# A change to a kernel

A Trainium2 kernel in raw Bass. Each change is traced through the code before it is run; then its result is given, and at the end why.

## The inputs

From the reference program:

~~~python
kernel_name = 'mk_metaformer_d4_conv_nhwc384_r4_c60a18'
~~~

The reference program's inputs, by name, type and shape:

~~~text
x: float32 [16, 16, 16, 96]
L0_conv_Wqkv: float32 [96, 288]
L0_conv_bqkv: float32 [288]
L0_conv_Wm: float32 [96, 96]
L0_conv_bm: float32 [96]
L0_conv_rel_table: float32 [49, 3]
L0_ffn_W1: float32 [384, 96]
L0_ffn_b1: float32 [384]
L0_ffn_W2: float32 [96, 384]
L0_ffn_b2: float32 [96]
L1_conv_w_qkv: float32 [96, 288]
L1_conv_w_out: float32 [96, 96]
L1_conv_b_out: float32 [96]
L1_ffn_gate_w: float32 [96, 4]
L1_ffn_gate_b: float32 [4]
L1_ffn_w1: float32 [4, 96, 384]
L1_ffn_b1: float32 [4, 384]
L1_ffn_w2: float32 [4, 384, 96]
L1_ffn_b2: float32 [4, 96]
L2_conv_w_pw1: float32 [96, 192]
L2_conv_star_scale: float32 [1]
L2_conv_star_bias: float32 [1]
L2_conv_w1: float32 [2, 8, 24, 24]
L2_conv_b1: float32 [2, 8, 24]
L2_conv_w2: float32 [2, 8, 24, 24]
L2_conv_b2: float32 [2, 8, 24]
L2_conv_w_pw2: float32 [192, 96]
L2_ffn_gate_w: float32 [96, 4]
L2_ffn_gate_b: float32 [4]
L2_ffn_w1: float32 [4, 96, 384]
L2_ffn_b1: float32 [4, 384]
L2_ffn_w2: float32 [4, 384, 96]
L2_ffn_b2: float32 [4, 96]
L3_conv_pwconv1_w: float32 [96, 192]
L3_conv_act1_scale: float32 [1]
L3_conv_act1_bias: float32 [1]
L3_conv_fc1_w: float32 [96, 24]
L3_conv_mlp_scale: float32 [1]
L3_conv_mlp_bias: float32 [1]
L3_conv_fc2_w: float32 [24, 768]
L3_conv_complex_weights: float32 [14, 8, 4, 2]
L3_conv_pwconv2_w: float32 [192, 96]
L3_ffn_gate_w: float32 [96, 4]
L3_ffn_gate_b: float32 [4]
L3_ffn_w1: float32 [4, 96, 384]
L3_ffn_b1: float32 [4, 384]
L3_ffn_w2: float32 [4, 384, 96]
L3_ffn_b2: float32 [4, 96]
~~~

## The kernel

This version passes the check below. Parts that the changes do not touch are left out, as marked.

~~~python
import numpy as np
import concourse.bass as bass
from concourse import mybir
from contextlib import ExitStack
F32 = mybir.dt.float32
F32R = mybir.dt.float32r
ALU = mybir.AluOpType
ACT = mybir.ActivationFunctionType
AX = mybir.AxisListType
P = 128
IMGS, HW, C = 16, 16, 96
TOK = IMGS * HW * HW
TILES = TOK // P
GT = 4
GROUPS = TILES // GT
GTOK = GT * P
HEADS, DH = 3, 32
QSCALE = DH ** -0.5
HID, EXP = 384, 4
# ... lines 20 to 31 left out
FG = 5
# ... lines 33 to 36 left out
def program(nc, a, out):
    ctx = ExitStack()
    with ctx:
        def sb(name, shape, dt=F32):
            return ctx.enter_context(nc.sbuf_tensor(name, shape, dt))
        def sem(name):
            return ctx.enter_context(nc.semaphore(name))
        PS = ctx.enter_context(nc.psum_tensor("PS", [P, 8, 512], F32))
        def bank(i, n=512, rows=P):
            return PS[0:rows, i, 0:n]
        TB = bank(7, 512, C)
        GP = PS[:, 4, EXP * C:EXP * C + GT * 2 * EXP]
        X = sb("X", [P, TILES * C])
        ident = sb("ident", [P, P])
# ... lines 51 to 64 left out
        onesf = sb("onesf", [P, P])
# ... lines 66 to 69 left out
        BI = sb("BI", [P, HEADS, 32])
        bm0 = sb("bm0", [P, 32])
        bm1 = sb("bm1", [P, 32])
        qT = sb("qT", [P, GTOK])
        V = sb("V", [P, GT, C])
        SC = sb("SC", [P, GT * HEADS * 64])
        mx = sb("mx", [P, HEADS * GT])
        PF = sb("PF", [P, HEADS, GT, P])
        PT = sb("PT", [P, HEADS, GTOK])
        sm = sb("sm", [P, HEADS * GT])
        rc = sb("rc", [P, HEADS * GT])
        OT = sb("OT", [C + 1, GTOK])
# ... lines 82 to 88 left out
        gsum2 = sb("gsum2", [P, 8])
        sg2 = sb("sg2", [P, CH * C])
        gmean = sb("gmean", [P, 16])
# ... lines 92 to 116 left out
        H = [sb(f"H{i}", [P, CK, GTOK]) for i in range(2)]
# ... lines 118 to 137 left out
        BL, BK, BR = 8, 24, 32
# ... lines 139 to 141 left out
        hflat = [H[i][:, :, :].rearrange("p a b -> p (a b)") for i in range(2)]
        WID = (2 * P, MED)
        R, HH = ([hflat[0][:, o:o + GT * w].rearrange("p (t m) -> p t m", t=GT) for w in WID] for o in (0, 1024))
        XP = [hflat[0][:, o:o + 1152].rearrange("p (c i r n) -> p c i r n", c=2, i=2, r=2) for o in (2048, 3200)]
        O1 = hflat[0][:, 4352:4352 + 1152].rearrange("p (q n) -> p q n", q=4)
        Z = hflat[1][:, 4608:4608 + 1152].rearrange("p (c i r n) -> p c i r n", c=2, i=2, r=2)
        CL = hflat[1][:, 0:1152].rearrange("p (c n) -> p c n", c=2)
        ZX = hflat[1][:, 1152:2304].rearrange("p (c n) -> p c n", c=2)
        XF = [hflat[0][0:C, o:o + 1024].rearrange("p (c r i f) -> p c r i f", c=2, r=2, i=2) for o in (2048, 3200)]
        HA = hflat[0][:, 4352:4352 + GT * MED].rearrange("p (t m) -> p t m", t=GT)
# ... lines 152 to 162 stand in the diff
        RB = sb("RB", [112, 3, 2 * HF])
        CW = Y2[0:NF].rearrange("p t c -> p (t c)")[:, 0:8 * HF]
        CWS = sb("CWS", [P, 8 * HF], F32R)
        fc1 = sb("fc1", [C, 24])
        fc2 = sb("fc2", [24, NF * MED])
# ... lines 168 to 182 left out
        ms_p, ms_v, ones_v, split_v = (sem(n) for n in ("ms_p", "ms_v", "ones_v", "split_v"))
        bias_pe, bias_v = sem("bias_pe"), sem("bias_v")
        wt_pe, wt_v, wm_s = sem("wt_pe"), sem("wt_v"), sem("wm_s")
        st_v, ag_p, xn_p = (sem(n) for n in ("st_v", "ag_p", "xn_p"))
        tp_pe, hi_a, lo_v, xt_used = (sem(n) for n in ("tp_pe", "hi_a", "lo_v", "xt_used"))
        xu = [sem(f"x_updated{i}") for i in range(8)]
        q_pe, k_pe, q_a, k_a, v_a, s_pe, sc_r, sc_a, mx_v, sub_v, exp_a = (
            sem(n) for n in ("q_pe", "k_pe", "q_a", "k_a", "v_a", "s_pe", "sc_r", "sc_a", "mx_v", "sub_v", "exp_a"))
        ptp_pe, pt_a, pt_v, tr_v, pv_pe, sum_v, rcp_v, nrm_v, ot_a, wo_pe = (
            sem(n) for n in ("ptp_pe", "pt_a", "pt_v", "tr_v", "pv_pe", "sum_v", "rcp_v", "nrm_v", "ot_a", "wo_pe"))
        ft_pe, fh_a, fl_v, fu_pe, y1_a, ab_v, gm1_v, gm2_v, g1_pe, g2_pe = (
            sem(n) for n in ("ft_pe", "fh_a", "fl_v", "fu_pe", "y1_a", "ab_v", "gm1_v", "gm2_v", "g1_pe", "g2_pe"))
        qs1_v, qs2_v = sem("qs1_v"), sem("qs2_v")
        fst_v, fag_p, fxn_p = (sem(n) for n in ("fst_v", "fag_p", "fxn_p"))
# ... lines 197 to 222 left out
        def xg(g):
            return X[:, ds(g * (GT * C), GT * C)]
# ... lines 225 to 232 left out
        def has(g, n, least=0, most=GROUPS - 1):
            return not isinstance(g, int) or least <= g + n <= most
        HALF = (slice(0, P // 2), slice(P // 2, P))
        def after(eng, s, value):
            if not (isinstance(value, int) and value <= 0):
# ... lines 238 to 244 stand in the diff
        def moe_walk(eng, body):
            walk(eng, body, -1, 1, 4, GROUPS - 1)
        def mixer_walk(eng, body, first):
            walk(eng, body, first, 1, 4, GROUPS)
        def opening(g):
            return isinstance(g, int) and g == -1
        def closing(g, phase):
            return isinstance(g, int) and g == GROUPS - 1 and phase < 7
# ... lines 253 to 265 left out
        def _(sp):
            with nc.allow_non_contiguous_dma(reason="small weights"):
# ... lines 268 to 296 left out
                for _ in range(1):
# ... lines 298 to 302 left out
                        sp.dma_start(B2[x][:].rearrange("p e d -> p (e d)"),
                                     a[nx + "_b2"].rearrange("e d -> (e d)").partition_broadcast(P))\
                            .then_inc(wmoe, 16)
                        sp.dma_start(M2[x][:], a[nx + "_w2"].rearrange("e (c p) d -> p (e c) d", p=P)).then_inc(wmoe, 16)
                    sp.dma_start(tie[:], a["k_tie"]).then_inc(wfft, 16)
# ... lines 308 to 314 stand in the diff
                            sp.dma_start(PWr[l][:].rearrange("i (b k) -> i b k", b=BL)[:, :, 0:BK],
                                         a[f"{nc_}_{w}"].rearrange("i (b k) -> i b k", b=BL)).then_inc(wfft, 16)
                            for b in range(4):
                                sp.dma_start(PO[l][b * BR:b * BR + BK, :, :],
# ... lines 319 to 326 left out
                    for k in range(2):
                        for r in range(2):
                            for h in range(2):
                                rows = slice(64 * h + BR * k, 64 * h + BR * k + BK)
# ... lines 331 to 336 left out
                    for k in range(2):
                        for r in range(2):
                            for o in range(2):
                                rows, cols = (slice(64 * x + BR * k, 64 * x + BR * k + BK) for x in (r, o))
# ... lines 341 to 350 left out
                sp.wait_ge(wt_v, 7)
# ... lines 352 to 365 left out
            for g in range(GROUPS):
                sp.wait_ge(xu[7], g + 1)
                sp.dma_start(out[g * GTOK:(g + 1) * GTOK, :].rearrange("(i p) c -> p i c", p=P),
                             X[:, g * GT * C:(g + 1) * GT * C].rearrange("p (i c) -> p i c", c=C)).then_inc(stored, 16)
            sp.wait_ge(stored, 16 * GROUPS)
        @block.gpsimd
        def _(pool):
            pool.memset(half[:], -0.5).then_inc(ms_p, 1)
            pool.memset(euler[:], EULER).then_inc(ms_p, 1)
            pool.memset(quarter[:], 0.25).then_inc(ms_p, 1)
            pool.wait_ge(ms_p, 3)
            def normalise(m, eps, n, have, part, x, xn, turned, done):
                def rows(v):
# ... lines 379 to 383 left out
                pool.tensor_tensor(m2[:, 0:n], stats[:, 0:n, 2], stats[:, 0:n, 5], ALU.add).then_inc(part, 1)
# ... lines 385 to 387 left out
                pool.tensor_scalar(m2[:, 0:n], m2[:, 0:n], 1.0 / C, eps, ALU.mult, ALU.add).then_inc(part, 1)
                pool.wait_ge(part, 6 * m + 2)
                pool.tensor_tensor(ve[:, 0:n], mdif[:, 0:n], quarter[:, 0:n], ALU.mult).then_inc(part, 1)
                after(pool, turned, m)
                pool.tensor_tensor(xn, x, rows(mean), ALU.subtract).then_inc(part, 1)
                pool.wait_ge(part, 6 * m + 3)
                pool.tensor_tensor(ve[:, 0:n], ve[:, 0:n], m2[:, 0:n], ALU.add).then_inc(part, 1)
# ... lines 395 to 397 left out
                pool.tensor_tensor(xn, xn, rows(rs), ALU.mult).then_inc(done, 1)
# ... lines 399 to 406 left out
            def moe(phase, k, e):
                def body(g, p):
# ... lines 409 to 411 left out
                    if has(g, 0):
                        pool.wait_ge(gate_v, NGV * b + NGV)
                        after(pool, xu[phase], g)
                        pool.tensor_tensor(GB, G[:].unsqueeze(3).to_broadcast([P, GT, EXP, C]),
                                           B2[e][:].unsqueeze(1).to_broadcast([P, GT, EXP, C]), ALU.mult).then_inc(gb_p, 1)
                        pool.wait_ge(gb_p, n + 1)
                        pool.tensor_tensor(GB[:, :, 0:2, :], GB[:, :, 0:2, :], GB[:, :, 2:4, :], ALU.add).then_inc(gb_p, 1)
                        pool.wait_ge(gb_p, n + 2)
                        pool.tensor_tensor(GB[:, :, 0, :], GB[:, :, 0, :], GB[:, :, 1, :], ALU.add).then_inc(gb_p, 1)
# ... lines 421 to 424 left out
                    if has(g, 0):
# ... lines 426 to 428 left out
                        pool.tensor_tensor(x, x, GB[:, :, 0, :], ALU.add).then_inc(xu[phase], 1)
                moe_walk(pool, body)
            def mixer2(g, p):
                if has(g, 3, 2, PREPS[4]):
                    prep(4, 3, g + 3)
                if has(g, 0):
                    after(pool, o_v, 2 * g)
                    for c in range(2):
                        pool.wait_ge(z_a, 4 * g + 2 * c + 2)
                        pool.tensor_tensor(ZX[:, c, :], Z[:, c].rearrange("p i r n -> p (i r n)"),
                                           XP[p][:, c].rearrange("p i r n -> p (i r n)"), ALU.add).then_inc(zx_p, 1)
            def mixer3(g, p):
                def sums(order):
                    for n in order:
# ... lines 443 to 446 left out
                        for r in range(2):
                            ins = pool.tensor_tensor(o[:, :, r, :], MA[:, j, r, :].rearrange("p (e n) -> p e n", e=2),
                                                     MB[:, j, 1 - r, :].rearrange("p (e n) -> p e n", e=2), ALU.add)
# ... lines 450 to 452 left out
                if has(g, 3, 2, PREPS[6]):
                    prep(6, 5, g + 3)
                if has(g, 0):
                    sums((2, 3))
# ... lines 457 to 465 stand in the diff
            pool.memset(PWr[0][:], 0.0).then_inc(ms_p, 1)
            pool.memset(PF[:], 0.0).then_inc(ms_p, 1)
            attention(0, 0)
            for q in range(FG):
                normalise(q, EPS_T, FT, fst_v, fag_p, X[:, q * FT * C:(q + 1) * FT * C], FX, ft_pe, fxn_p)
# ... lines 471 to 480 left out
        def _(act):
            with nc.allow_non_contiguous_dma(reason="small weights"):
                act.dma_start(ident[:], a["k_ident"]).then_inc(watt, 16)
                act.dma_start(raw[0:C, 0:3 * C], a["L0_conv_Wqkv"]).then_inc(watt, 16)
                act.wait_ge(ms_v, 1)
# ... lines 486 to 495 left out
            def prep_hi(m, p, ups=None):
# ... lines 497 to 501 left out
                act.activation(XH[p][0:C, :], TB, ACT.Copy).then_inc(hi_a, 1)
# ... lines 503 to 506 left out
            def attention(phase, ka):
                bs = 32 if ka == 0 else 64
                def body(g, p):
# ... lines 510 to 512 left out
                    if has(g, 0) and ka == 1:
                        after(act, pv_pe, n)
                        for h in range(HEADS):
                            act.wait_ge(ptp_pe, 3 * g + h + 1)
                            act.activation(PT[:, h, :], bank(h), ACT.Copy).then_inc(pt_a, 1)
                    if has(g, 1):
                        act.wait_ge(sub_v, n + 2)
                        act.activation(SC[:, 0:GT * HEADS * bs], SC[:, 0:GT * HEADS * bs], ACT.Exp).then_inc(exp_a, 1)
# ... lines 521 to 539 stand in the diff
            prep_hi(0, 0)
            prep_hi(1, 1)
            attention(0, 0)
            for q in range(-1, FG):
                if 0 <= q + 1 < FG:
# ... lines 545 to 552 left out
                if 0 <= q + 1 < FG:
                    for c in range(CH):
                        act.wait_ge(cl_v, 3 * (q + 1) + c + 1)
                        after(act, fd_pe, 2 * (q + 1))
                        act.activation(YH[:, c, :], Y1[(q + 1) % 2][:, c, :], ACT.Gelu, scale=qs[:, 0:1]).then_inc(ge_a, 1)
# ... lines 558 to 560 left out
            def moe(phase, k, e):
                def gelus(b, p, lo, hi):
                    for c in GELUS[lo:hi]:
                        act.wait_ge(up_pe, CK * b + c + 1)
                        after(act, dn_pe, 4 * b - 4)
                        act.activation(H[p][:, c, :], bank(UB[c]), ACT.Gelu, bias=B1[e][:, c:c + 1]).then_inc(gelu_a, 1)
# ... lines 567 to 589 left out
            def mix_relu(kc, k, g):
# ... lines 591 to 594 left out
                for i in range(2):
                    if i == 1:
                        act.wait_ge(xt_used, 8 * k + g + 2)
                    ts = slice(2 * i, 2 * i + 2)
                    act.activation(R[kc][:, ts, :], bank(h_bank(kc, g, i), 2 * WID[kc]).rearrange("p (t m) -> p t m", t=2), ACT.Relu)\
                       .then_inc(r_a, 1)
            def mix_star(g, i):
                ts = slice(2 * i, 2 * i + 2)
                act.wait_ge(r_a, 2 * (8 + g + 1) + i + 1)
                act.activation(R[1][:, ts, :], R[1][:, ts, :], ACT.Square).then_inc(sq_a, 1)
# ... lines 605 to 608 left out
            def mix_square(g):
                for i in range(2):
                    ts = slice(2 * i, 2 * i + 2)
                    act.wait_ge(r_a, 2 * (g + 1) + i + 1)
                    act.activation(R[0][:, ts, :], R[0][:, ts, :], ACT.Square).then_inc(sq2_a, 1)
            def mix_spectrum(g, p):
                for n, j in enumerate(BY_IMAGE):
# ... lines 616 to 618 left out
                    act.activation(XP[1 - p][:, c, i, :, :], bank(dft_bank(g, j), 2 * FR).rearrange("p (r n) -> p r n", r=2), ACT.Copy,
                                   scale=SBc[0][:, 0:1]).then_inc(dc_a, 1)
# ... lines 621 to 628 left out
            def mix_out(kc, g):
# ... lines 630 to 632 left out
                act.activation(PF3, PS[:, PBK, 0:4 * C].rearrange("p (i n) -> p i n", i=2), ACT.Copy).then_inc(ps_a, 2)
# ... lines 634 to 672 left out
            def complex_weights():
                for j in range(4):
                    act.wait_ge(cw_pe, j + 1)
                    act.activation(CW[:, 2 * j * HF:2 * (j + 1) * HF], bank(CWB[j], 2 * HF, NF), ACT.Copy,
                                   scale=-1.0 if j == 3 else 1.0).then_inc(cw_a, 1)
# ... lines 678 to 703 left out
        def _(dve):
            for i in range(3):
                dve.memset(GBr[i][:, EXP:], 0.0)
            dve.memset(raw[C:P, :], 0.0).then_inc(ms_v, 1)
            def halves(hi, lo, src, count):
                dve.tensor_copy(hi, src).then_inc(split_v, 1)
                dve.wait_ge(split_v, count + 1)
                dve.tensor_tensor(lo, src, hi.bitcast(F32), ALU.subtract).then_inc(split_v, 1)
            def prep_stats(m, n, prev, this):
                if isinstance(n, int) and n >= GROUPS:
                    dve.wait_ge(this, n - GROUPS + 1)
# ... lines 715 to 723 left out
            def prep_lo(m, p, pool=None):
                dve.wait_ge(hi_a, m + 1)
                dve.tensor_tensor(XL[p][0:C, :], TB, XH[p][0:C, :].bitcast(F32), ALU.subtract).then_inc(lo_v, 1)
                if pool is not None:
                    after(dve, f1_pe, pool - 1)
                    dve.tensor_reduce(pl[:, p, :], TB.rearrange("p (i n) -> p i n", i=2), AX.X, ALU.add).then_inc(pool_v, 1)
# ... lines 730 to 736 left out
            def ffn_lo(q):
                dve.wait_ge(fh_a, q + 1)
                dve.tensor_tensor(FL[0:C, :].rearrange("p (u n) -> p u n", u=2), PS[0:C, FT_BANKS[min(q, 1)], 0:3 * P],
                                  FH[0:C, :].bitcast(F32).rearrange("p (u n) -> p u n", u=2), ALU.subtract)\
                   .then_inc(fl_v, 1)
            def first_max(q, j):
                dve.wait_ge(y1_a, 6 * q + j + 1)
                dve.tensor_reduce(am[:, 0, j:j + 1], Y1[q % 2][:, j // 2, (j % 2) * 3 * P:(j % 2 + 1) * 3 * P],
                                  AX.X, ALU.max, apply_absolute_value=True).then_inc(ab_v, 1)
            def attention(phase, ka, prev):
                bs = 32 if ka == 0 else 64
                scv = SC[:, 0:GT * HEADS * bs].rearrange("p (u j) -> p u j", j=bs)
                sct = SC[:, 0:GT * HEADS * bs].rearrange("p (t h j) -> p t h j", t=GT, h=HEADS)
                scu = SC[:, 0:GT * HEADS * bs].rearrange("p (a v j) -> p a v j", a=2, j=bs)
                S = scores(ka).rearrange("p u t h j -> p u (t h) j")
                upd = xu[phase]
                def body(g, p):
                    n, m = 8 * ka + g, 8 * ka + g
                    if has(g, 3, 2, PREPS[phase]):
                        prep_stats(m + 3, g + 3, prev, upd)
                    if has(g, 2, 2, PREPS[phase]):
# ... lines 758 to 782 stand in the diff
                        dve.wait_ge(sum_v, n + 2)
                        dve.reciprocal(rc[:], sm[:]).then_inc(rcp_v, 1)
                        dve.wait_ge(rcp_v, n + 2)
                        if ka == 1:
                            after(dve, ptp_pe, 3 * g + 3)
                            for q in range(P // bs):
                                rows = slice(q * bs, (q + 1) * bs)
                                ins = dve.tensor_tensor(PF[rows, :, :, rows].rearrange("p h t j -> p t h j"), sct[rows],
                                                        rc[rows].rearrange("p (t h) -> p t h", h=HEADS).unsqueeze(3)
                                                        .to_broadcast([bs, GT, HEADS, bs]), ALU.mult)
                            ins.then_inc(nrm_v, 1)
                        else:
                            dve.tensor_tensor(scv, scv, rc[:].unsqueeze(2).to_broadcast([P, HEADS * GT, bs]), ALU.mult)\
# ... lines 796 to 806 stand in the diff
                            dve.wait_ge(xu[0], 2)
                            ffn_stats(0)
                        if g == 6:
                            ffn_lo(0)
                            ffn_stats(1)
                            expert_weights(0)
                        if g == GROUPS - 1:
                            for j in range(6):
                                first_max(0, j)
                    if ka == 1 and isinstance(g, int) and g == GROUPS:
                        mixer_weights()
                        expert_weights(1)
                attention_walk(dve, body)
            prep_stats(0, 0, (x_first, 16), None)
# ... lines 821 to 827 stand in the diff
            for i in range(2):
                ins = dve.memset(XH[i][C:C + 1, :].bitcast(F32), 1.0)
            ins.then_inc(ones_v, 1)
            prep_stats(1, 1, (x_first, 16), None)
            dve.wait_ge(watt, 16 * 12)
            for w in range(2):
                halves(WAh[w][:], WAl[w][:], raw[:, w * 3 * C:(w + 1) * 3 * C], 2 * w)
# ... lines 835 to 841 stand in the diff
            for k in range(2):
                cols = slice(16 * k, 16 * k + 16)
                ins = dve.tensor_tensor(BI[:, :, cols], bp, bm0[:, cols].unsqueeze(1).to_broadcast([P, HEADS, 16]), ALU.mult)
            ins.then_inc(bias_v, 1)
# ... lines 846 to 851 stand in the diff
            dve.wait_ge(wt_pe, 2)
            dve.tensor_copy(w2t[:], bank(2, CH * C).rearrange("p (c o) -> p c o", c=CH)).then_inc(wt_v, 1)
            dve.wait_ge(wt_v, 2)
            dve.tensor_reduce(gsum[0:C, 0:FG], w1t[:, 0:FG * gs1].rearrange("p (g n) -> p g n", g=FG), AX.X, ALU.add)
            dve.tensor_reduce(gsum2[:, 0:FG], w2t[:, :, 0:FG * gs2].rearrange("p c (g n) -> p g c n", g=FG), AX.XY, ALU.add)\
               .then_inc(wt_v, 1)
            dve.memset(W1B[:].bitcast(F32), 0.0)
            dve.memset(W2B[:], 0.0).then_inc(wt_v, 1)
            dve.wait_ge(wt_pe, 3)
            dve.tensor_scalar(gmean[:, 0:FG], bank(3, FG), 1.0 / (gs1 * C), None, ALU.mult)
            dve.tensor_scalar(gmean[:, 8:8 + FG], bank(4, FG), 1.0 / (gs2 * HID), None, ALU.mult).then_inc(wt_v, 1)
            dve.wait_ge(wt_v, 5)
            s2 = sg2[:].rearrange("p (c o) -> p c o", c=CH)
            for g in range(FG):
                c1, c2 = slice(g * gs1, (g + 1) * gs1), slice(g * gs2, (g + 1) * gs2)
                dve.tensor_scalar(sg[0:C, c1], w1t[:, c1], gmean[0:C, g:g + 1], None, ALU.is_lt)
                ins = dve.tensor_scalar(s2[:, :, c2], w2t[:, :, c2], gmean[:, 8 + g:9 + g], None, ALU.is_lt)
            ins.then_inc(wt_v, 1)
            dve.wait_ge(wt_v, 6)
            for g in range(FG):
                c1, c2 = slice(g * gs1, (g + 1) * gs1), slice(g * gs2, (g + 1) * gs2)
                dve.scalar_tensor_tensor(W1B[0:C, c1], w1t[:, c1], gmean[0:C, g:g + 1], sg[0:C, c1], ALU.is_gt, ALU.subtract)
                ins = dve.scalar_tensor_tensor(W2B[:, :, c2], w2t[:, :, c2], gmean[:, 8 + g:9 + g], s2[:, :, c2],
                                               ALU.is_gt, ALU.subtract)
            ins.then_inc(wt_v, 1)
# ... lines 877 to 882 left out
            def zero_rows(e, buffers):
                dve.wait_ge(dn_pe, 4 * GROUPS * (e + 1))
# ... lines 885 to 887 left out
            def mixer_weights():
# ... lines 889 to 892 left out
                dve.wait_ge(wfft, 16 * NWFFT)
                for i in range(2):
                    halves(PWh[i][:], PWl[i][:], PWr[i][:], MW + 3 * i)
                    w = BW1[:, :, 1, 0:64] if i == 0 else BW[1][64:P, :, 0:64]
# ... lines 897 to 906 stand in the diff
                dve.wait_ge(qs2_v, 3 * r + 1)
                dve.reciprocal(qr[:, 1:2], qe[:, 1:2])
                dve.tensor_scalar(ql[:, 1, 0:1], qe[:, 1:2], QCLIP / QB, None, ALU.mult)
                dve.tensor_scalar(ql[:, 1, 1:2], qe[:, 1:2], -QCLIP / QB, None, ALU.mult).then_inc(qs2_v, 1)
                dve.wait_ge(qs2_v, 3 * r + 2)
                dve.tensor_scalar(qs[:, 1:2], qr[:, 1:2], QB, None, ALU.mult).then_inc(qs2_v, 1)
            for q in range(-1, FG + 1):
                r, first, output = q - 1, 0 <= q + 1 < FG, 0 <= q < FG
                for j in range(6):
                    if 0 < q + 1 < FG:
                        first_max(q + 1, j)
                    if r >= 0 and j == 2:
                        dve.wait_ge(g2_pe, 2 * r + 1)
                        dve.tensor_reduce(gmx[:, 1:2], PS[0:1, 7, 256:256 + P], AX.X, ALU.max).then_inc(gm2_v, 1)
                    if r >= 0 and j == 4:
                        second_scale(r)
                if first:
                    dve.wait_ge(ab_v, 6 * (q + 2))
                    dve.tensor_reduce(am1[:, 0:1], am[:, 0, :], AX.X, ALU.max).then_inc(gm1_v, 1)
                if r >= 0:
# ... lines 927 to 929 left out
                    dve.scalar_tensor_tensor(x6(r), Y2[:], qs[:, 1:2], x6(r), ALU.mult, ALU.add).then_inc(xu[1], 1)
                if q + 3 < FG:
                    ffn_stats(q + 3)
                if first:
                    dve.wait_ge(g1_pe, 2 * (q + 1) + 1)
                    dve.tensor_reduce(gmx[:, 0:1], PS[0:1, 7, 0:P], AX.X, ALU.max).then_inc(gm1_v, 1)
                    dve.wait_ge(g1_pe, 2 * (q + 1) + 2)
                    dve.tensor_scalar(qe[:, 0:1], PS[:, 7, P:P + 1], QEPS, None, ALU.add).then_inc(qs1_v, 1)
# ... lines 938 to 940 left out
                    dve.tensor_scalar(ql[:, 0, 1:2], qe[:, 0:1], -QCLIP / QB, None, ALU.mult).then_inc(qs1_v, 1)
                    dve.wait_ge(qs1_v, 3 * (q + 1) + 2)
                    after(dve, ge_a, 3 * (q + 1))
                    dve.tensor_scalar(qs[:, 0:1], qr[:, 0:1], QB, None, ALU.mult).then_inc(qs1_v, 1)
# ... lines 945 to 949 left out
                if output:
                    after(dve, xu[1], q)
                    for u in range(2):
                        dve.wait_ge(fd_pe, 2 * q + u + 1)
                        dve.tensor_tensor(Y2[:, 3 * u:3 * u + 3, :], bank(3 + u, 3 * C).rearrange("p (t c) -> p t c", t=3),
                                          b2bc[:].unsqueeze(1).to_broadcast([P, 3, C]), ALU.add).then_inc(y2_v, 1)
                    dve.wait_ge(y2_v, 3 * q + 2)
                    dve.tensor_reduce(am1[:, 1:2], Y2[:], AX.XY, ALU.max, apply_absolute_value=True).then_inc(gm2_v, 1)
                if FG - 2 <= q < FG:
                    dve.wait_ge(fxn_p, FG)
# ... lines 960 to 963 left out
            def gating_head(b, m, b_layer):
                dve.wait_ge(xt_used, m + 1)
                dve.tensor_tensor(gs[:], GP.rearrange("p (t e) -> p t e", t=GT),
                                  GBr[b_layer][:].unsqueeze(1).to_broadcast([P, GT, 2 * EXP]), ALU.add).then_inc(gate_v, 1)
                dve.wait_ge(gate_v, NGV * b + 1)
                sc = gs[:, :, 0:EXP]
                dve.tensor_tensor(sc, sc, gs[:, :, EXP:], ALU.add).then_inc(gate_v, 1)
                dve.wait_ge(gate_v, NGV * b + 2)
                dve.tensor_reduce(smx[:], sc, AX.X, ALU.max).then_inc(gate_v, 1)
                dve.wait_ge(gate_v, NGV * b + 3)
                dve.tensor_tensor(dl[:], sc, smx[:].unsqueeze(2).to_broadcast([P, GT, EXP]), ALU.subtract).then_inc(gate_v, 1)
            def gating_tail(b):
# ... lines 976 to 980 left out
                dve.tensor_reduce(s0[:], ex[:], AX.X, ALU.add).then_inc(gate_v, 1)
# ... lines 982 to 986 left out
                dve.tensor_tensor(cg[:], cg[:], ce[:], ALU.add).then_inc(gate_v, 1)
                dve.wait_ge(gate_v, NGV * b + 7)
                dve.tensor_reduce(rk[:], cg[:], AX.X, ALU.add).then_inc(gate_v, 1)
                dve.wait_ge(gate_v, NGV * b + 8)
                dve.scalar_tensor_tensor(me[:], rk[:], 2.0, ex[:], ALU.is_lt, ALU.mult).then_inc(gate_v, 1)
                dve.wait_ge(gate_v, NGV * b + 9)
                dve.tensor_reduce(s1[:], me[:], AX.X, ALU.add).then_inc(gate_v, 1)
                dve.wait_ge(gate_v, NGV * b + 10)
                dve.scalar_tensor_tensor(s1[:], s0[:], 1e-9, s1[:], ALU.mult, ALU.add).then_inc(gate_v, 1)
# ... lines 996 to 998 left out
                dve.tensor_tensor(G[:], me[:], s0[:].unsqueeze(2).to_broadcast([P, GT, EXP]), ALU.mult).then_inc(gate_v, 1)
# ... lines 1000 to 1094 left out
            def routing_star(i, n=2):
                w = n // 2
                dve.wait_ge(rt_a, 2 * i + 2 * w)
                dve.tensor_scalar(hh[:, 0:n], hq[:, 0:n], msb[:, 0:1], msb[:, 1:2], ALU.mult, ALU.add).then_inc(rt_v, w)
            def routing_max(i, n=2):
# ... lines 1100 to 1102 left out
                dve.tensor_reduce(lmx[:, :, 0:n], L.rearrange("p f c i -> p c i f"), AX.X, ALU.max).then_inc(rt_v, w)
# ... lines 1104 to 1106 left out
            def routing_norm(i, n=2):
                w = n // 2
                dve.wait_ge(le_a, i + w)
                dve.tensor_reduce(lsum[:, :, 0:n], le[:, :, :, 0:n].rearrange("p f c i -> p c i f"), AX.X, ALU.add).then_inc(rt_v, w)
# ... lines 1111 to 1114 left out
                dve.tensor_tensor(RTm[:, :, 0:n, :].rearrange("p c i f -> p f c i"), le[:, :, :, 0:n],
                                  lrc[:, :, 0:n].unsqueeze(1).to_broadcast([C, NF, 2, n]), ALU.mult).then_inc(rt_m, w)
            def routing_out(i, p):
                dve.wait_ge(rt_h, i + 1)
                dve.tensor_tensor(RT[p][32:32 + NF, :, :].rearrange("p q c -> p (q c)"), bank(route_bank(i), 4 * C, NF),
                                  RT[p][0:NF, :, :].rearrange("p q c -> p (q c)").bitcast(F32), ALU.subtract).then_inc(rt_x, 1)
            def complex_weights():
# ... lines 1122 to 1126 left out
                dve.tensor_tensor(CWS[64:64 + NF, :], CW[:], CWS[0:NF, :].bitcast(F32), ALU.subtract).then_inc(cw_v, 1)
# ... lines 1128 to 1130 left out
            def mixer3(g, p):
                m = 40 + g
                prep = has(g, 2, 2, PREPS[6])
                def products(order):
                    for n in order:
# ... lines 1136 to 1141 left out
                        dve.tensor_tensor(MA[:, j, :, :], XF[p][:, c, :, i, :], W[:, 0], ALU.mult).then_inc(prod_v, 1)
                        dve.tensor_tensor(MB[:, j, :, :], XF[p][:, c, :, i, :], W[:, 1], ALU.mult).then_inc(prod_v, 1)
# ... lines 1144 to 1170 left out
        def _(pe):
            def three(o, wh, wl, xh, xl):
                pe.matmul(o, wh, xh, start=True, stop=False)
                pe.matmul(o, wh, xl, start=False, stop=False)
                return pe.matmul(o, wl, xh, start=False, stop=True)
            def prep_turn(m, windows=False, extra=None):
# ... lines 1177 to 1180 left out
                for t in range(GT):
                    o = TB[:, t * P:(t + 1) * P]
                    if windows:
                        o = o.rearrange("p (h r c) -> p r h c", h=2, r=8)
                    ins = pe.transpose(o, XN[:, t, :], ident[:])
                ins.then_inc(tp_pe, 1)
            def weight_sums():
                pe.wait_ge(wt_v, 3)
                pe.matmul(PS[:, 3, 0:FG], onesf[0:C, :], gsum[0:C, 0:FG], start=True, stop=True)
                pe.matmul(PS[:, 4, 0:FG], onesf[:], gsum2[:, 0:FG], start=True, stop=True).then_inc(wt_pe, 1)
                pe.wait_ge(wt_v, 5)
            def ffn_turn(q):
                pe.wait_ge(fxn_p, q + 1)
                after(pe, fl_v, q)
                for t in range(FT):
                    ins = pe.transpose(PS[0:C, FT_BANKS[min(q, 1)].start + t // 3, (t % 3) * P:(t % 3 + 1) * P], FX[:, t, :], ident[:])
                ins.then_inc(ft_pe, 1)
            def ffn_up(q, j):
                c, u = j // 2, j % 2
                if j == 0:
                    pe.wait_ge(fl_v, q + 1)
                after(pe, y1_a, 6 * q + j - 2)
                w, us = W1B[:, c * P:(c + 1) * P], slice(u * 3 * P, (u + 1) * 3 * P)
                pe.matmul(bank(j % 3, 3 * P), w, FH[:, us], start=True, stop=False)
                pe.matmul(bank(j % 3, 3 * P), w, FL[:, us], start=False, stop=True).then_inc(fu_pe, 1)
            def attention(phase, ka):
                wh, wl = WAh[ka], WAl[ka]
                bs = 32 if ka == 0 else 64
                def body(g, p):
                    n, m = 8 * ka + g, 8 * ka + g
                    more = has(g, 1)
                    if ka == 0 and isinstance(g, int) and g == GROUPS - 1:
                        pe.wait_ge(q_a, GROUPS)
                        pe.wait_ge(k_a, GROUPS)
                        ffn_turn(0)
                    if more:
                        pe.wait_ge(q_a, n + 2)
# ... lines 1218 to 1223 stand in the diff
                                ins = pe.matmul(scores(ka)[rows, t // 2, t % 2], qT[:, ts], kT[:, :, ts], start=True, stop=True)
                        ins.then_inc(s_pe, 1)
                    if has(g, 0):
                        pe.wait_ge(v_a, n + 1)
                        if ka == 1:
                            pe.wait_ge(nrm_v, n + 1)
                            pe.wait_ge(q_a, n + 2 if more else n + 1)
                            pe.wait_ge(k_a, n + 2 if more else n + 1)
                            for h in range(HEADS):
                                for t in range(GT):
                                    ins = pe.transpose(PS[:, h, t * P:(t + 1) * P], PF[:, h, t, :], ident[:])
                                ins.then_inc(ptp_pe, 1)
                        else:
                            pe.wait_ge(tr_v, g + 1)
                    if has(g, -1):
                        if not has(g, 0):
                            pe.wait_ge(xu[phase], g - 1)
# ... lines 1241 to 1279 stand in the diff
            pe.wait_ge(watt, 16 * 12)
            prep_turn(0)
            for j in range(16):
                ins = pe.matmul(PS[:, 0, j * HEADS:(j + 1) * HEADS], EH[:, j, :], rel[:], start=True, stop=True)
            ins.then_inc(bias_pe, 1)
# ... lines 1285 to 1288 left out
            ins.then_inc(wt_pe, 1)
            for c in range(CH):
                ins = pe.transpose(PS[:, 2, c * C:(c + 1) * C], w2raw[:, c * P:(c + 1) * P], ident[0:C, 0:C])
            ins.then_inc(wt_pe, 1)
            pe.wait_ge(split_v, 4)
            pe.wait_ge(bias_v, 2)
            pe.wait_ge(wt_v, 1)
            pe.wait_ge(ms_v, 3)
            pe.wait_ge(ones_v, 1)
            attention(0, 0)
            pe.wait_ge(xu[0], GROUPS)
# ... lines 1300 to 1307 left out
            def second_max(r):
                pe.wait_ge(gm2_v, 2 * r + 1)
                pe.wait_ge(qs1_v, 3 * min(r + 1, FG - 1) + 1)
                pe.transpose(PS[0:1, 7, 256:256 + P], am1[:, 1:2], ident[:]).then_inc(g2_pe, 1)
            def second_scale(r):
                pe.wait_ge(gm2_v, 2 * r + 2)
                pe.matmul(PS[:, 7, 384:385], onesf[0:1, :], gmx[:, 1:2], start=True, stop=True).then_inc(g2_pe, 1)
            for q in range(-1, FG + 1):
# ... lines 1316 to 1325 left out
                if 0 <= q + 1 < FG:
                    pe.wait_ge(gm1_v, 2 * (q + 1) + 1)
                    after(pe, qs2_v, 3 * (q - 1) + 1)
                    pe.transpose(PS[0:1, 7, 0:P], am1[:, 0:1], ident[:]).then_inc(g1_pe, 1)
# ... lines 1330 to 1333 left out
                if 0 <= q + 1 < FG:
                    pe.wait_ge(gm1_v, 2 * (q + 1) + 2)
                    pe.matmul(PS[:, 7, P:P + 1], onesf[0:1, :], gmx[:, 0:1], start=True, stop=True).then_inc(g1_pe, 1)
# ... lines 1337 to 1339 left out
            pe.wait_ge(qs2_v, 3 * (FG - 1) + 1)
# ... lines 1341 to 1343 left out
            def moe(phase, k, e, busy):
                def up(b, p, lo, hi, turned=None):
                    for c in range(lo, hi):
                        if isinstance(b, int) and b == 8 * e:
                            if c == busy:
                                pe.wait_ge(xu[phase - 1], GROUPS)
                            if c == 5:
                                pe.wait_ge(lo_v, 8 * k + 2)
                        if c == 11 and turned is not None:
                            pe.wait_ge(lo_v, turned)
                            if phase == 5 and isinstance(b, int) and b - 8 * e + 1 >= GROUPS:
                                pe.wait_ge(pool_v, b - 8 * e + 2 - GROUPS)
# ... lines 1356 to 1360 left out
                    for c in range(lo, hi):
                        rows, cs = slice(c % 3 * 32, c % 3 * 32 + 32), slice(c * P, (c + 1) * P)
                        pe.matmul(bank(UB[c]), M1h[e][rows, cs], XL[p][rows, :], start=False, stop=True).then_inc(up_pe, 1)
                def gate(b, p):
                    after(pe, gate_v, NGV * b - NGV + 1)
                    for t in range(GT):
                        ts, o = slice(t * P, (t + 1) * P), 2 * t * EXP
# ... lines 1368 to 1430 left out
            def mix_h(kc, k, g, p):
                m = 8 * k + g
                pe.wait_ge(lo_v, m + 2)
                for t in range(GT):
                    ts = slice(t * P, (t + 1) * P)
# ... lines 1436 to 1478 left out
            def first_mlp(g, p):
                for c in range(2):
                    for r in range(2):
                        for h in range(2):
                            rows = slice(64 * h, 64 * h + 64)
# ... lines 1484 to 1552 left out
            def mixer3(g, p):
                def weights(order):
# ... lines 1555 to 1656 left out
    both = np.stack([inv2, inv2 * np.array([1, -1])[:, None, None]], 0)
# ... lines 1658 to 1671 left out
~~~

## The check

Each version is built for the chip and then run in the instruction-level simulator with its race detector on. The run must end, and the outputs must be finite and agree with the reference within bounds. A version can fail by a data race, a semaphore race, a deadlock, NaN or inf, wrong values, a read of memory that it has not written, or a refusal by the build. The simulator fills memory that was never written with NaN and refuses most reads of bytes that still belong to an earlier tile.

## Change 1, to the kernel above

~~~diff
--- before.py
+++ after.py
@@ -152,11 +152,13 @@
         OF = [hflat[1][:, o:o + 1024].rearrange("p (c i n) -> p c i n", c=2, i=2) for o in (2304, 3840)]
         PF3 = hflat[1][:, 3456:3456 + 384].rearrange("p (i n) -> p i n", i=2)
         OU = hflat[1][:, 2304:2304 + 1152].rearrange("p (c i r n) -> p c i r n", c=2, i=2, r=2)
-        PA = [hflat[1][:, o:o + HEADS * GTOK].rearrange("p (h t) -> p h t", h=HEADS) for o in (3072, 4608)]
+        PA = [hflat[1][:, o:o + GT * HEADS * 32] for o in (3072, 3456)]
         kT = hflat[0][:, 4608:4608 + HEADS * GTOK].rearrange("p (h t) -> p h t", h=HEADS)
         Y1 = [hflat[1][:, o:o + CH * FT * P].rearrange("p (c n) -> p c n", c=CH) for o in (0, CH * FT * P)]
         FX = hflat[0][:, CH * FT * P:CH * FT * P + FT * C].rearrange("p (t c) -> p t c", t=FT)
         FT_BANKS = (slice(0, 2), slice(5, 7))
+        PV0 = slice(0, 7, 2)
+        VB, WB0 = (3, 2), (3, 6)
         YH = hflat[0][:, 0:CH * FT * P].rearrange("p (c n) -> p c n", c=CH)
         EH = hflat[0][0:49, 0:16 * P].rearrange("p (j n) -> p j n", j=16)
         cwx = sb("cwx", [112, 2 * NF])
@@ -238,7 +240,7 @@
                 eng.wait_ge(s, value)
         def scores(ka):
             if ka == 0:
-                return PS[:, 3:4, 0:GT * HEADS * 32].rearrange("p b (u t h j) -> p (b u) t h j", u=2, t=2, h=HEADS)
+                return PS[:, 5:6, 0:GT * HEADS * 32].rearrange("p b (u t h j) -> p (b u) t h j", u=2, t=2, h=HEADS)
             return PS[:, 3:5, 0:2 * HEADS * 64].rearrange("p u (t h j) -> p u t h j", t=2, h=HEADS)
         def attention_walk(eng, body):
             walk(eng, body, -2, 1, 4, GROUPS)
@@ -308,7 +310,7 @@
                     sp.dma_start(FDFT[:], a["k_dft"]).then_inc(wfft, 16)
                     sp.dma_start(GDFT[:], a["k_idft"]).then_inc(wfft, 16)
                     sp.dma_start(RB[:], a["k_bicubic"]).then_inc(wfft, 16)
-                    sp.wait_ge(ms_p, 5)
+                    sp.wait_ge(ms_p, 4)
                     for l, (w, nc_) in enumerate((("w_pw1", "L2_conv"), ("pwconv1_w", "L3_conv"))):
                         w2 = a["L2_conv_w_pw2" if l == 0 else "L3_conv_pwconv2_w"]
                         if l == 0:
@@ -457,9 +459,6 @@
             prep(0, 0, 0)
             prep(0, 0, 1)
             for i in range(2):
-                ins = pool.memset(PA[i], 0.0)
-            ins.then_inc(ms_p, 1)
-            for i in range(2):
                 pool.memset(BW[i][:], 0.0)
                 pool.memset(BB[i][:], 0.0)
             pool.memset(PO[0][:], 0.0)
@@ -521,19 +520,27 @@
                     if has(g, 0):
                         act.wait_ge(pv_pe, n + 1)
                         after(act, wo_pe, n)
-                        act.activation(OT[0:C, :], bank(5, 512, C), ACT.Copy).then_inc(ot_a, 1)
+                        if ka == 1:
+                            act.activation(OT[0:C, :], bank(5, 512, C), ACT.Copy).then_inc(ot_a, 1)
+                        else:
+                            act.activation(OT[0:C, :].rearrange("c (t q j) -> c q t j", t=GT, q=4),
+                                           PS[0:C, PV0, 0:GTOK // 4].rearrange("c q (t j) -> c q t j", t=GT), ACT.Copy).then_inc(ot_a, 1)
                     if has(g, 2):
-                        act.wait_ge(q_pe, n + 3)
                         after(act, s_pe, n + 2)
-                        act.activation(qT[0:C, :], bank(0, 512, C), ACT.Copy, scale=QSCALE).then_inc(q_a, 1)
+                        if ka == 1:
+                            act.wait_ge(q_pe, n + 3)
+                            act.activation(qT[0:C, :], bank(0, 512, C), ACT.Copy, scale=QSCALE).then_inc(q_a, 1)
                         act.wait_ge(k_pe, n + 3)
                         for h in range(HEADS):
                             rows = slice(h * DH, (h + 1) * DH)
                             ins = act.activation(kT[rows, h, :], PS[rows, 1, :], ACT.Copy)
                         ins.then_inc(k_a, 1)
+                        if ka == 0:
+                            act.wait_ge(q_pe, n + 3)
+                            act.activation(qT[0:C, :], bank(0, 512, C), ACT.Copy, scale=QSCALE).then_inc(q_a, 1)
                     if has(g, 1):
                         act.wait_ge(xt_used, m + 2)
-                        act.activation(V[:].rearrange("p t c -> p (t c)"), bank(2, GT * C), ACT.Copy).then_inc(v_a, 1)
+                        act.activation(V[:].rearrange("p t c -> p (t c)"), bank(VB[ka], GT * C), ACT.Copy).then_inc(v_a, 1)
                     if has(g, 3, 2, PREPS[phase]):
                         prep_hi(m + 3, 1 - p)
                 attention_walk(act, body)
@@ -758,25 +765,17 @@
                         prep_lo(m + 2, p)
                     if has(g, 1):
                         dve.wait_ge(s_pe, n + 2)
+                        dve.tensor_reduce(mx[:].rearrange("p (u v) -> p u v", u=2), S, AX.X, ALU.max).then_inc(mx_v, 1)
+                        dve.wait_ge(mx_v, n + 2)
                         if ka == 0:
                             after(dve, tr_v, g + 1)
-                            dve.tensor_tensor(sct, scores(0).rearrange("p u t h j -> p (u t) h j"),
-                                              BI[:].unsqueeze(1).to_broadcast([P, GT, HEADS, bs]), ALU.add).then_inc(sc_r, 1)
-                            dve.wait_ge(sc_r, n + 2)
-                            dve.tensor_reduce(mx[:], scv, AX.X, ALU.max).then_inc(mx_v, 1)
-                        else:
-                            dve.tensor_reduce(mx[:].rearrange("p (u v) -> p u v", u=2), S, AX.X, ALU.max).then_inc(mx_v, 1)
-                        dve.wait_ge(mx_v, n + 2)
-                        if ka == 0:
-                            dve.tensor_tensor(scv, scv, mx[:].unsqueeze(2).to_broadcast([P, HEADS * GT, bs]), ALU.subtract)\
-                               .then_inc(sub_v, 1)
                         else:
                             after(dve, nrm_v, n + 1)
-                            dve.tensor_tensor(scu, S, mx[:].rearrange("p (u v) -> p u v", u=2).unsqueeze(3)
-                                              .to_broadcast([P, 2, GT * HEADS // 2, bs]), ALU.subtract).then_inc(sub_v, 1)
+                        dve.tensor_tensor(scu, S, mx[:].rearrange("p (u v) -> p u v", u=2).unsqueeze(3)
+                                          .to_broadcast([P, 2, GT * HEADS // 2, bs]), ALU.subtract).then_inc(sub_v, 1)
                     if has(g, -1):
                         dve.wait_ge(wo_pe, n)
-                        dve.tensor_tensor(xg(g - 1), xg(g - 1), bank(6, GT * C), ALU.add).then_inc(upd, 1)
+                        dve.tensor_tensor(xg(g - 1), xg(g - 1), bank(WB0[ka], GT * C), ALU.add).then_inc(upd, 1)
                     if has(g, 1):
                         dve.wait_ge(exp_a, n + 2)
                         dve.tensor_reduce(sm[:], scv, AX.X, ALU.add).then_inc(sum_v, 1)
@@ -796,11 +795,7 @@
                                .then_inc(nrm_v, 1)
                             dve.wait_ge(nrm_v, n + 2)
                             after(dve, pv_pe, g)
-                            for q in range(P // bs):
-                                rows = slice(q * bs, (q + 1) * bs)
-                                ins = dve.transpose(PA[1 - p][rows, :, :].rearrange("p h (t j) -> p t h j", t=GT)[:, :, :, rows],
-                                                    sct[rows])
-                            ins.then_inc(tr_v, 1)
+                            dve.transpose(PA[1 - p], SC[:, 0:GT * HEADS * bs]).then_inc(tr_v, 1)
                     if ka == 0 and isinstance(g, int):
                         if g == 5:
                             dve.wait_ge(xn_p, 8)
@@ -821,7 +816,6 @@
             for i in range(2):
                 dve.memset(XH[i][C:P, :].bitcast(F32), 0.0)
                 dve.memset(XL[i][C:P, :].bitcast(F32), 0.0)
-            dve.memset(qT[C:P, :], 0.0)
             dve.memset(OT[C:C + 1, :], 1.0)
             dve.memset(onesf[:], 1.0).then_inc(ms_v, 1)
             dve.wait_ge(ms_v, 2)
@@ -835,7 +829,7 @@
             prep_lo(0, 0)
             dve.memset(FH[C:P].bitcast(F32), 0.0)
             dve.memset(FL[C:P].bitcast(F32), 0.0)
-            dve.memset(kT, 0.0).then_inc(ms_v, 1)
+            dve.memset(kT[0:C], 0.0).then_inc(ms_v, 1)
             prep_lo(1, 1)
             dve.wait_ge(bias_pe, 1)
             bp = bank(0, 16 * HEADS).rearrange("p (j h) -> p h j", h=HEADS)
@@ -846,6 +840,9 @@
             dve.wait_ge(bias_v, 1)
             dve.tensor_tensor(BI[:], BI[:], bm1[:].unsqueeze(1).to_broadcast([P, HEADS, 32]), ALU.add).then_inc(bias_v, 1)
             dve.wait_ge(bias_v, 2)
+            dve.tensor_copy(qT[C:P, :].rearrange("p (r j) -> p r j", j=32), ident[C:P, C:P].unsqueeze(1).to_broadcast([P - C, GTOK // 32, 32]))
+            dve.tensor_copy(kT[C:P].rearrange("p h (r j) -> p h r j", j=32),
+                            BI[C:P].unsqueeze(2).to_broadcast([P - C, HEADS, GTOK // 32, 32])).then_inc(bias_v, 1)
             gs1, gs2 = HID // FG, C // FG
             dve.wait_ge(wt_pe, 1)
             dve.tensor_copy(w1t[:], bank(1, HID, C)).then_inc(wt_v, 1)
@@ -897,10 +894,11 @@
                     if i == 0:
                         dve.tensor_scalar(SBc[0][:, 2:3], SBc[0][:, 1:2], float(HW), None, ALU.mult)
                     dve.tensor_scalar(w, w, -1.0, None, ALU.mult).then_inc(split_v, 1)
-            dve.wait_ge(ms_p, 4)
             attention(0, 0, (xin, 16 * 3))
             dve.wait_ge(xu[0], GROUPS)
-            dve.wait_ge(ms_p, 6)
+            dve.wait_ge(s_pe, GROUPS)
+            dve.memset(qT[C:P, :], 0.0).then_inc(ms_v, 1)
+            dve.wait_ge(ms_p, 5)
             def second_scale(r):
                 dve.wait_ge(g2_pe, 2 * r + 2)
                 dve.tensor_scalar(qe[:, 1:2], PS[:, 7, 384:385], QEPS, None, ALU.add).then_inc(qs2_v, 1)
@@ -1218,6 +1216,11 @@
                         pe.wait_ge(k_a, n + 2)
                         if has(g, 0):
                             pe.wait_ge(sub_v, n + 1)
+                        if isinstance(g, int) and g == -1:
+                            if ka == 0:
+                                pe.wait_ge(bias_v, 3)
+                            else:
+                                pe.wait_ge(ms_v, 4)
                         for t in range(GT):
                             for w in range(P // bs):
                                 rows, ts = slice(w * bs, (w + 1) * bs), slice(t * P + w * bs, t * P + (w + 1) * bs)
@@ -1241,39 +1244,55 @@
                         pe.wait_ge(ot_a, n)
                         for t in range(GT):
                             for rows in HALF:
-                                ins = pe.matmul(PS[rows, 6, t * C:(t + 1) * C], OT[:, t * P + rows.start:t * P + rows.stop],
+                                ins = pe.matmul(PS[rows, WB0[ka], t * C:(t + 1) * C], OT[:, t * P + rows.start:t * P + rows.stop],
                                                 WM[ka][:], start=True, stop=True)
                         ins.then_inc(wo_pe, 1)
                     if has(g, 0):
                         if ka == 1:
                             pe.wait_ge(pt_a, 3 * g + 3)
-                        weights = PT if ka == 1 else PA[p]
-                        after(pe, ot_a, n)
+                        elif isinstance(g, int) and g == GROUPS - 1:
+                            pe.wait_ge(fl_v, 1)
+                        if not has(g, -1):
+                            after(pe, ot_a, n)
                         for t in range(GT):
-                            for h in range(HEADS):
-                                rows = slice(h * DH, (h + 1) * DH)
-                                o = PS[rows, 5, t * P:(t + 1) * P]
-                                if ka == 1:
-                                    o = o.rearrange("p (r h c) -> p h r c", h=2, r=8)
-                                ins = pe.matmul(o, V[:, t, rows], weights[:, h, t * P:(t + 1) * P], start=True, stop=True)
+                            if ka == 1:
+                                for h in range(HEADS):
+                                    rows = slice(h * DH, (h + 1) * DH)
+                                    o = PS[rows, 5, t * P:(t + 1) * P].rearrange("p (r h c) -> p h r c", h=2, r=8)
+                                    ins = pe.matmul(o, V[:, t, rows], PT[:, h, t * P:(t + 1) * P], start=True, stop=True)
+                            else:
+                                for q in range(P // bs):
+                                    keys = slice(q * bs, (q + 1) * bs)
+                                    for h in range(HEADS):
+                                        rows = slice(h * DH, (h + 1) * DH)
+                                        ins = pe.matmul(PS[rows, 2 * q, t * bs:(t + 1) * bs], V[keys, t, rows],
+                                                        PA[p][keys, (t * HEADS + h) * bs:(t * HEADS + h + 1) * bs], start=True, stop=True)
                         ins.then_inc(pv_pe, 1)
                     if has(g, 2):
                         xh, xl = XH[p], XL[p]
                         pe.wait_ge(lo_v, m + 3)
-                        three(bank(0, 512, C), wh[:, 0:C], wl[:, 0:C], xh[:], xl[:]).then_inc(q_pe, 1)
+                        if ka == 1:
+                            three(bank(0, 512, C), wh[:, 0:C], wl[:, 0:C], xh[:], xl[:]).then_inc(q_pe, 1)
                         three(bank(1, 512, C), wh[:, C:2 * C], wl[:, C:2 * C], xh[:], xl[:]).then_inc(k_pe, 1)
+                        if ka == 0:
+                            if has(g, 0):
+                                pe.wait_ge(ot_a, n + 1)
+                            three(bank(0, 512, C), wh[:, 0:C], wl[:, 0:C], xh[:], xl[:]).then_inc(q_pe, 1)
                     if ka == 0 and isinstance(g, int) and g == -2:
                         weight_sums()
                     if more:
                         xh, xl = XH[1 - p], XL[1 - p]
+                        if ka == 0 and has(g, -1):
+                            pe.wait_ge(xu[0], g)
                         for t in range(GT):
                             ts = slice(t * P, (t + 1) * P)
-                            ins = three(PS[:, 2, t * C:(t + 1) * C], xh[:, ts], xl[:, ts], wh[:, 2 * C:], wl[:, 2 * C:])
+                            ins = three(PS[:, VB[ka], t * C:(t + 1) * C], xh[:, ts], xl[:, ts], wh[:, 2 * C:], wl[:, 2 * C:])
                         ins.then_inc(xt_used, 1)
                     if has(g, 3, 2, PREPS[phase]):
                         prep_turn(m + 3, ka == 1 and has(g, 3))
                     if ka == 0 and isinstance(g, int) and g == GROUPS - 1:
                         pe.wait_ge(wt_v, 7)
+                        pe.wait_ge(ot_a, GROUPS)
                         for j in range(6):
                             ffn_up(0, j)
                 attention_walk(pe, body)
~~~

### Trace

1. The hunks, in order.
 - PA becomes two [128, 384] views of `hflat[1]` at 3072 and 3456. `PV0` (banks 0, 2, 4, 6), `VB` = (3, 2) and `WB0` = (3, 6) are new.
 - `scores(0)` moves from bank 3 to bank 5.
 - The SP wait on `ms_p` goes from 5 to 4; the pool memset of PA and its increment go.
 - ACT: the OT copy for ka = 0 reads four banks; k is copied before q; V is read from `VB[ka]`.
 - DVE: the bias add and `sc_r` go; max and subtract read PSUM directly; the X add reads `WB0[ka]`; one transpose replaces the loop.
 - DVE setup: the qT tail memset goes, the kT memset covers 0:C, two copies fill rows 96..127, and `bias_v` reaches 3.
 - DVE after attention 0: wait `s_pe` 8, zero the qT tail, `ms_v` 4; the `ms_p` 6 wait becomes 5 and the `ms_p` 4 wait goes.
 - PE: new waits at g = -1, WO into bank 3, PV split by key block over four banks, k before q, V into bank 3, and new waits on `xu[0]`, `fl_v` and `ot_a`.

2. Is the folded bias right? For 32 queries i, rows 96..127 add sum_r ident[96+r, 96+i] * BI[96+r, h, j] = BI[96+i, h, j]. The old add used BI at the query's own partition, so BI must repeat every 32 partitions. The masks are 32 wide in j and halves of 16, which fits; the contents of `k_` tables are left out. QSCALE touches only rows 0:C. Values are plausible.

3. Who writes those rows? `ident` is covered by `dve.wait_ge(watt, 16 * 12)`, BI by `dve.wait_ge(bias_v, 2)`. Shapes are [32, 16, 32] and [32, 3, 16, 32] on both sides. PE takes them after `pe.wait_ge(bias_v, 3)` at g = -1. The kT zero memset covers 0:C only, the copy covers C:P. Closed. For ka = 1 the qT tail is zeroed after `s_pe` 8 and signalled by `ms_v` 4: raw 1, onesf 2, kT 3, tail 4 in the printed code.

4. The `ms_p` counts: three constants, then PWr gives 4 and PF gives 5. SP waits 4 for PWr, DVE waits 5. Consistent.

5. Transpose layout: SC is (t h j) with 32-wide blocks, so PA[32q + j, (3t+h)*32 + i] = SC[32q + i, (3t+h)*32 + j]. PV contracts over keys 32q.. with V[keys, t, rows], giving output [channel, query] in bank 2q, columns 32t... The OT copy puts q, t, j at t*128 + q*32 + j. Correct. Each row tile q has its own bank, which meets the rule in the Trainium skill's PSUM page that different row tiles must not share a bank at once.

6. Does PA collide with Y1? Y1[0] with six tiles is 0:2304, PA is 3072:3840, and Y1[1] is first written in the FFN's second group. Closed.

7. SC reuse: the body at g leaves `tr_v` = g + 2, so `after(dve, tr_v, g + 1)` is met by the previous body before the subtract overwrites SC. mx is rewritten only after `exp_a`, which implies `sub_v`. Closed.

8. Bank 3. WO(g-1) at g follows `v_a` g+1. V(g+1) follows `pe.wait_ge(xu[0], g)`, so WO's result has been added. At g = 8, WO(7) waits `xu[0]` 7. At g = -1, V(0) follows `weight_sums`, which ends in `pe.wait_ge(wt_v, 5)`, after the gmean reads. Closed.

9. Bank 5. Scores(g+1) wait `sub_v` g+1, and no one else uses the bank in ka = 0. Closed.

10. Bank 0, middle trip g = 3. PV(3) follows `q_a` 5, so q(4) has been read. OT(3) reads the bank and gives `ot_a` 4; q(5) waits `pe.wait_ge(ot_a, n + 1)` = 4. Closed while has(g, 2) holds.

11. Bank 0, last trips. At g = 6, has(6, 2) is false, so the `ot_a` 7 wait in that branch is not issued. PE issues PV(6) (`pv_pe` 7), then `pe.wait_ge(xu[0], 6)`, then V(7). `xu[0]` 6 comes from DVE after `wo_pe` 6, and says nothing of OT(6).
 PE at g = 7 begins with `pe.wait_ge(q_a, GROUPS)`, `pe.wait_ge(k_a, GROUPS)` and `ffn_turn(0)`. FT_BANKS[0] is banks 0 and 1; t = 0 writes PS[0:96, 0, 0:128]. Those are exactly the bytes of PV(6), q = 0, which OT(6) reads. Is `ot_a` 7 known by then?

12. `q_a` 8 and `k_a` 8 are given in ACT body 5, before OT(6) in ACT body 6. `ffn_turn(0)` itself waits `fxn_p` 1; its `after(pe, fl_v, 0)` is nothing. `fxn_p` 1 is Pool's normalisation, fed by `ffn_stats(0)` at the end of DVE body 5, which waited `xn_p` 8 and `xu[0]` 2. DVE body 5 has seen at most `exp_a` 7 and `pv_pe` 5, both before OT(6). Could Pool learn of OT(6) otherwise? The printed consumer of `ot_a` is PE: `pe.wait_ge(ot_a, n)` = 7 stands in the WO branch of body 7, after `ffn_turn(0)`. ACT's next increment after OT(6), `v_a` 8, is also waited on after it. An `xu[0]` 7 would need WO(6), itself after the turn. So no chain reaches the turn from OT(6).

13. The old code was safe here: bank 0 held only q, covered by `q_a` 8, while PV sat in bank 5. The new `pe.wait_ge(fl_v, 1)` protects the opposite direction (turn read before PV(7)), and `pe.wait_ge(ot_a, GROUPS)` protects ffn_up. Neither covers PV(6) read against the turn's write. In time, Pool's several wide operations may make the turn late, but nothing fixes that order. The bank rule is broken too: an ACT read and a PE write on one bank and quadrant.

14. Deadlock question: PV(7) needs `fl_v` 1, which needs `fh_a` 1 from ACT. Its place is left out. If it lay after ACT's OT(7) there would be a cycle, but lines 510 to 512 at the head of ACT's body leave room for it. Not decided by the printed lines.

15. The rest of the tail: ffn_up uses banks 0, 1, 2 after `ot_a` 8; later turns use banks 5 and 6 after `xu[0]` 8. Closed.

16. Weighing: the layout, bias and counts hold. The one fault on printed lines is the unordered pair at g = 7: ACT's OT(6) read of bank 0 against `ffn_turn(0)`'s transpose into it. It exists on every schedule as a missing order, so a data race is the forecast, with the hidden `fh_a` position as a lesser risk of a hang.

Verdict before the run: it fails with a data race (chance of passing: 17 in 100).

### Result

The version failed with a data race.

~~~text
PsumBankConflict: PSUM bank conflict (core 0): PE WRITE(PS) and the earlier Activation READ(PS) both use PSUM bank 0, partitions 0-31, and nothing orders them: the earlier instruction is Activation instruction #74 and engine PE is only synchronized with Activation instructions through #72.
Prior Instruction I-2284 : ACT Activation wait:S[wo_pe]>=6 out=[dt.float32@OT_set:[[512, 96], [32, 4], [128, 4], [1, 32]]] in=[dt.float32@PS_set:[[4096, 96], [1024, 4], [1, 128]], 0, 1, 0] func=ActivationFunctionType.Copy  update:S[ot_a]++1
Current Instruction I-8533 :  PE Matmult wait:S[fxn_p]>=1 out=[dt.float32@PS_set:[[4096, 96], [1, 128]]] in=[dt.float32@ident_set:[[128, 128], [1, 128]], dt.float32@H0_set+2304:[[6144, 128], [1, 96]]] start_tensor_calc=True stop_tensor_calc=True is_transpose=True tile_size=(128, 128) tile_position=(0, 0) 
~~~

## Trying a fix

Step 11 of the trace found this fault. Activation #74 is OT(6), waiting `wo_pe` 6 and reading bank 0; I-8533 is the first transpose of `ffn_turn(0)`. PE knows Activation only through #72, so PE must wait for `ot_a` 7 before that turn.

~~~diff
--- before.py
+++ after.py
@@ -1211,4 +1211,5 @@
                         pe.wait_ge(q_a, GROUPS)
                         pe.wait_ge(k_a, GROUPS)
+                        pe.wait_ge(ot_a, GROUPS - 1)
                         ffn_turn(0)
                     if more:
~~~

`ot_a` 7 is the increment of OT(6), so its bank 0 read ends before the turn writes. OT(6) needs `pv_pe` 7 and `wo_pe` 6, both issued in PE body 6. A hang from this added wait needs the `fh_a` copy to stand before OT(6); only #73 lies between, which is likely the exp, so that copy likely comes in body 7. A later hidden fault is the remaining risk. Chance of passing: 84 in 100.

The patched version passed the check.

The run confirms that one wait closes the race and lets the kernel end with right values; the patched version was not run on a chip. The patch cures the fault and keeps the whole change, giving up only a possible overlap of `ffn_turn(0)` with OT(6). "PE must wait" before the turn is one choice: a turn moved behind `pe.wait_ge(ot_a, n)` would also be ordered. The place of the `fh_a` copy was a guess at left-out lines.

## Why change 1 failed

The deciding rule, in the message and in the Trainium skill's PSUM page, is that two engines must not touch one bank and quadrant at once. In the passing kernel bank 0 held only q here, covered by `pe.wait_ge(q_a, GROUPS)`, and PV had bank 5. A chip would raise `PSUM_COLLISION` or read wrong data if the two overlapped. Pool's delay may hide it, but nothing guarantees that.

The trace in hindsight. The forecast was right, by the real cause. Steps 11 and 12 decided it, and both hold: the guarded `ot_a` wait falls away at g = 6, and no other chain reaches the turn. Step 12 also assumed that no left-out line supplies the order, which the message bears out.

The patched version's pass bears on two doubts. It keeps `pe.wait_ge(fl_v, 1)` before PV(7) and ends, so the hang weighed in step 14 does not occur. It also keeps the folded bias and gives values within the check's bounds, which supports step 2, although the mask tables are left out.

To carry over. When a change moves a result into a PSUM bank that a later phase reuses, check the last trips, where a wait guarded by a condition such as `has(g, 2)` is no longer issued, and find the wait that orders the last reader before the next phase's first write.
